# Reworked final phase: all residual chunks held in SBUF, adds shared between GpSimd and Vector, first and last chunks handled in halves

A Trainium2 kernel in raw Bass, reviewed for correctness before it was run.

## The reference

~~~python
import numpy as np
import jax
import jax.numpy as jnp
def _softmax(x, axis=-1):
    return jax.nn.softmax(x, axis=axis)
def _gelu(x):
    return jax.nn.gelu(x, approximate=True)
def _silu(x):
    return jax.nn.silu(x)
def _sigmoid(x):
    return jax.nn.sigmoid(x)
def _layernorm(x, axis=-1, eps=1e-05):
    m = jnp.mean(x, axis=axis, keepdims=True)
    v = jnp.var(x, axis=axis, keepdims=True)
    return (x - m) / jnp.sqrt(v + eps)
def _scatter_add(tgt, idx, src, axis=0):
    return tgt.at[idx].add(src)
def _segment_sum(src, seg, n):
    return jax.ops.segment_sum(src, seg, n)
kernel_name = 'mk_sandwich_d1_jaxref_r4_6f48b5'
def setup_inputs(seed: int=0):
    np.random.seed(seed)
    _w = jnp.asarray
    def _L0_attn_setup():
        import jax, jax.numpy as jnp
        import numpy as np
        D_MODEL, D_HIDDEN = (256, 512)
        B, L = (4, 1024)
        def _lin(x, w, b=None):
            y = jnp.einsum('bld,od->blo', x, w)
            return y if b is None else y + b
        def _depthwise_conv(x, conv_w, conv_b):
            lhs = jnp.transpose(x, (0, 2, 1))
            y = jax.lax.conv_general_dilated(lhs, conv_w, window_strides=(1,), padding=[(1, 1)], dimension_numbers=('NCH', 'OIH', 'NCH'), feature_group_count=D_MODEL)
            y = y + conv_b[None, :, None]
            return jnp.transpose(y, (0, 2, 1))
        key = jax.random.key(seed)
        ks = jax.random.split(key, 16)
        r = lambda k, shape, s: s * jax.random.normal(k, shape, dtype=jnp.float32)
        inp = {'x': r(ks[0], (B, L, D_MODEL), 1.0), 'w1': r(ks[1], (D_MODEL, D_MODEL), 0.02), 'w2': r(ks[2], (D_MODEL, D_MODEL), 0.02), 'w3': r(ks[3], (D_MODEL, D_MODEL), 0.02), 'conv_w': r(ks[4], (D_MODEL, 1, 3), 0.1), 'conv_b': r(ks[5], (D_MODEL,), 0.02), 'A_w': r(ks[6], (D_HIDDEN, D_MODEL), 0.001), 'A_b': jnp.ones((D_HIDDEN,), jnp.float32), 'B_w': r(ks[7], (D_HIDDEN, D_MODEL), 0.02), 'B_b': jnp.zeros((D_HIDDEN,), jnp.float32), 'C_w': r(ks[8], (D_MODEL, D_HIDDEN), 0.02), 'C_b': jnp.zeros((D_MODEL,), jnp.float32), 'D_w': r(ks[9], (D_MODEL, D_MODEL), 0.02), 'D_b': jnp.zeros((D_MODEL,), jnp.float32), 'dl_w': r(ks[10], (D_HIDDEN, D_MODEL), 0.001), 'dl_b': -5.0 * jnp.ones((D_HIDDEN,), jnp.float32)}
        return inp
    _L0_attn_in = _L0_attn_setup()
    def _L0_ffn_setup():
        import jax, jax.numpy as jnp
        import numpy as np
        B, S, D, F, E, K = (4, 512, 256, 1024, 8, 2)
        FS = 256
        LN_EPS = 1e-05
        def _swiglu(x, gu_w, dn_w):
            gate, up = jnp.split(x @ gu_w, 2, axis=-1)
            gate = jnp.clip(gate, -10.0, 10.0)
            return jax.nn.silu(gate) * up @ dn_w
        key = jax.random.key(seed)
        ks = jax.random.split(key, 6)
        s = 0.02
        return {'x': jax.random.normal(ks[0], (B, S, D), jnp.float32), 'ln_gamma': jnp.ones((D,), jnp.float32), 'ln_beta': jnp.zeros((D,), jnp.float32), 'router_w': jax.random.normal(ks[1], (D, E), jnp.float32) * s, 'gate_up_w': jax.random.normal(ks[2], (E, D, 2 * F), jnp.float32) * s, 'down_w': jax.random.normal(ks[3], (E, F, D), jnp.float32) * s, 'shared_gate_up_w': jax.random.normal(ks[4], (D, 2 * FS), jnp.float32) * s, 'shared_down_w': jax.random.normal(ks[5], (FS, D), jnp.float32) * s}
    _L0_ffn_in = _L0_ffn_setup()
    _d = {'L0_attn_x': _L0_attn_in['x'], 'L0_attn_w1': _L0_attn_in['w1'], 'L0_attn_w2': _L0_attn_in['w2'], 'L0_attn_w3': _L0_attn_in['w3'], 'L0_attn_conv_w': _L0_attn_in['conv_w'], 'L0_attn_conv_b': _L0_attn_in['conv_b'], 'L0_attn_A_w': _L0_attn_in['A_w'], 'L0_attn_A_b': _L0_attn_in['A_b'], 'L0_attn_B_w': _L0_attn_in['B_w'], 'L0_attn_B_b': _L0_attn_in['B_b'], 'L0_attn_C_w': _L0_attn_in['C_w'], 'L0_attn_C_b': _L0_attn_in['C_b'], 'L0_attn_D_w': _L0_attn_in['D_w'], 'L0_attn_D_b': _L0_attn_in['D_b'], 'L0_attn_dl_w': _L0_attn_in['dl_w'], 'L0_attn_dl_b': _L0_attn_in['dl_b'], 'L0_ffn_ln_gamma': _L0_ffn_in['ln_gamma'], 'L0_ffn_ln_beta': _L0_ffn_in['ln_beta'], 'L0_ffn_router_w': _L0_ffn_in['router_w'], 'L0_ffn_gate_up_w': _L0_ffn_in['gate_up_w'], 'L0_ffn_down_w': _L0_ffn_in['down_w'], 'L0_ffn_shared_gate_up_w': _L0_ffn_in['shared_gate_up_w'], 'L0_ffn_shared_down_w': _L0_ffn_in['shared_down_w']}
    _x0 = _d['L0_attn_x']
    _d['L0_attn_x'] = jax.random.normal(jax.random.fold_in(jax.random.key(seed), 1), (4, 1024, 256), dtype=_x0.dtype)
    del _x0
    return _d
def reference(L0_attn_x, L0_attn_w1, L0_attn_w2, L0_attn_w3, L0_attn_conv_w, L0_attn_conv_b, L0_attn_A_w, L0_attn_A_b, L0_attn_B_w, L0_attn_B_b, L0_attn_C_w, L0_attn_C_b, L0_attn_D_w, L0_attn_D_b, L0_attn_dl_w, L0_attn_dl_b, L0_ffn_ln_gamma, L0_ffn_ln_beta, L0_ffn_router_w, L0_ffn_gate_up_w, L0_ffn_down_w, L0_ffn_shared_gate_up_w, L0_ffn_shared_down_w):
    def _L0_attn_ref(x, w1, w2, w3, conv_w, conv_b, A_w, A_b, B_w, B_b, C_w, C_b, D_w, D_b, dl_w, dl_b):
        import jax, jax.numpy as jnp
        import numpy as np
        D_MODEL, D_HIDDEN = (256, 512)
        B, L = (4, 1024)
        def _lin(x, w, b=None):
            y = jnp.einsum('bld,od->blo', x, w)
            return y if b is None else y + b
        def _depthwise_conv(x, conv_w, conv_b):
            lhs = jnp.transpose(x, (0, 2, 1))
            y = jax.lax.conv_general_dilated(lhs, conv_w, window_strides=(1,), padding=[(1, 1)], dimension_numbers=('NCH', 'OIH', 'NCH'), feature_group_count=D_MODEL)
            y = y + conv_b[None, :, None]
            return jnp.transpose(y, (0, 2, 1))
        x = _lin(x, w1)
        x = _depthwise_conv(x, conv_w, conv_b)
        x = jax.nn.silu(x)
        x_delta = jax.nn.softplus(_lin(x, dl_w, dl_b))
        A_t = _lin(x, A_w, A_b)
        A_bar = jnp.exp(-x_delta * A_t)
        B_x = _lin(x, B_w, B_b)
        A_cum = jnp.cumprod(A_bar, axis=1)
        h = jnp.cumsum(B_x * A_cum, axis=1)
        ssm_out = _lin(h, C_w, C_b) + _lin(x, D_w, D_b)
        x_res = jax.nn.silu(_lin(ssm_out, w2))
        z = ssm_out * x_res
        out = ssm_out + _lin(z, w3)
        return out
    def _L0_ffn_ref(x, ln_gamma, ln_beta, router_w, gate_up_w, down_w, shared_gate_up_w, shared_down_w):
        import jax, jax.numpy as jnp
        import numpy as np
        B, S, D, F, E, K = (4, 512, 256, 1024, 8, 2)
        FS = 256
        LN_EPS = 1e-05
        def _swiglu(x, gu_w, dn_w):
            gate, up = jnp.split(x @ gu_w, 2, axis=-1)
            gate = jnp.clip(gate, -10.0, 10.0)
            return jax.nn.silu(gate) * up @ dn_w
        b, s, d = x.shape
        xf = x.reshape(-1, d)
        mu = jnp.mean(xf, axis=-1, keepdims=True)
        var = jnp.var(xf, axis=-1, keepdims=True)
        xn = (xf - mu) * jax.lax.rsqrt(var + LN_EPS) * ln_gamma + ln_beta
        logits = xn @ router_w
        probs = jax.nn.softmax(logits, axis=-1)
        topv, topi = jax.lax.top_k(probs, K)
        topv = topv / jnp.sum(topv, axis=-1, keepdims=True)
        comb = jnp.sum(jax.nn.one_hot(topi, E, dtype=xn.dtype) * topv[..., None], axis=1)
        out = jnp.zeros_like(xf)
        for e in range(E):
            out = out + comb[:, e:e + 1] * _swiglu(xn, gate_up_w[e], down_w[e])
        out = out + _swiglu(xn, shared_gate_up_w, shared_down_w)
        return out.reshape(b, s, d)
    x = L0_attn_x
    x = x + _layernorm(_L0_attn_ref(_layernorm(x, axis=-1), L0_attn_w1, L0_attn_w2, L0_attn_w3, L0_attn_conv_w, L0_attn_conv_b, L0_attn_A_w, L0_attn_A_b, L0_attn_B_w, L0_attn_B_b, L0_attn_C_w, L0_attn_C_b, L0_attn_D_w, L0_attn_D_b, L0_attn_dl_w, L0_attn_dl_b), axis=-1)
    x = x + _layernorm(_L0_ffn_ref(_layernorm(x, axis=-1), L0_ffn_ln_gamma, L0_ffn_ln_beta, L0_ffn_router_w, L0_ffn_gate_up_w, L0_ffn_down_w, L0_ffn_shared_gate_up_w, L0_ffn_shared_down_w), axis=-1)
    return x
_drawn_inputs = setup_inputs
def setup_inputs(seed=0):
    import zlib
    import numpy as np
    out = dict(_drawn_inputs(seed))
    spreads = {'L0_attn_A_b': (1.0, 0.2),
     'L0_attn_B_b': (0.0, 0.1),
     'L0_attn_C_b': (0.0, 0.1),
     'L0_attn_D_b': (0.0, 0.1),
     'L0_attn_dl_b': (-5.0, 0.2),
     'L0_ffn_ln_gamma': (1.0, 0.2),
     'L0_ffn_ln_beta': (0.0, 0.1)}
    factors = {'L0_attn_A_w': 52.368, 'L0_attn_D_w': 4.325, 'L0_attn_dl_w': 55.353}
    for name, (base, spread) in spreads.items():
        noise = np.random.default_rng([zlib.crc32(name.encode()), seed]).standard_normal(out[name].shape)
        drawn = base * np.exp(spread * noise) if base else spread * noise
        out[name] = jnp.asarray(drawn.astype(out[name].dtype))
    for name, factor in factors.items():
        out[name] = (out[name] * factor).astype(out[name].dtype)
    return out
~~~

## The kernel before

This version passed the check below.

Parts that the change does not touch are left out, as marked.

~~~python
import concourse.bass as bass
from concourse import mybir
from contextlib import ExitStack
F32 = mybir.dt.float32
F32R = mybir.dt.float32r
I32 = mybir.dt.int32
ALU = mybir.AluOpType
ACT = mybir.ActivationFunctionType
AX = mybir.AxisListType
P = 128
B, L, D, H = 4, 1024, 256, 512
E, F, FS, K = 8, 1024, 256, 2
T = B * L
DC, HC, FC, SC = D // P, H // P, F // P, FS // P
HALF = 512
HT = HALF // P
LT = L // P
TT = T // P
EPS = 1e-5
CLIP = 10.0
LINEAR = 16.0
DL_AT, A_AT, B_AT = 0, DC * H, DC * 2 * H
C_AT = DC * 3 * H
DD_AT = C_AT + HC * D
W_COLS = DD_AT + DC * D
W1_AT, W2_AT, W3_AT = 0, DC * D, 2 * DC * D
RT_AT = 3 * DC * D
F_COLS = RT_AT + DC * E
SGU_AT, SDN_AT = 0, DC * 2 * FS
S_COLS = SDN_AT + SC * D
V_CW, V_CB = 0, 3 * DC
V_AB = V_CB + DC
V_BB, V_DLB = V_AB + HC, V_AB + 2 * HC
V_CDB = V_DLB + HC
V_G, V_BE = V_CDB + 2 * DC, V_CDB + 3 * DC
V_COLS = V_BE + DC
G = 256
GT = G // P
NS = E - 1
NP = ((T * K + E * (P - 1)) // P - NS) // GT
SLOTS = NP + NS
LEAD, BODY, REPEATS = 5, 4, 6
CW = 4 * P + D
MAXG = T // G + 1
CAP = T + G
ROW = D + 4
ID, CODE, SECOND, MORE = D, D + 1, D + 2, D + 3
SPARE = E * CAP
WB = E * FC // B
WS = 3
R_AT = 16
H_AT, XNT_AT, FULL_AT = 146560, 162944, 220224
D_HI, D_LO, PAD = 0, D, 16
GU_HI, GU_LO = 2 * D + PAD, 2 * D + PAD + 4 * P
W_ROW, PLACE = GU_LO + 4 * P, 1600
XS = 5
def mixer(nc, x, w_e, w_s, weights, full, consts, shared, xs_dram, x1_dram, acc_dram, fill, vec, ident,
          tok_id, pad, zeros, neg_half, tables, group_expert, group_change, group_row, group_code, out):
    with ExitStack() as ctx:
        def sb(name, shape, dt=F32):
            return ctx.enter_context(nc.sbuf_tensor(name, shape, dt))
        def sem(name):
            return ctx.enter_context(nc.semaphore(name))
# ... lines 64 to 135 left out
        banks = [ctx.enter_context(nc.psum_tensor(f"bank{i}", [P, HALF], F32)) for i in range(8)]
# ... lines 137 to 179 left out
        def free(engine, what):
            if what == "x_ps":
                engine.wait_ge(yn_ready, 2 * B + 1)
            elif what == "gu_ps":
                engine.wait_ge(s_hid, 4 * B)
            elif what == "down_ps":
                engine.wait_ge(s_out, 4 * B)
                engine.wait_ge(slots_ready, B + 2)
            elif what == "xg":
                engine.wait_ge(s_done, 4 * B + 2)
                engine.wait_ge(cv_ready, 4 * B + 2)
            elif what == "gate":
                engine.wait_ge(xs_lo_ready, 4 * B)
                engine.wait_ge(plan_ready, 1)
            elif what == "tables":
                engine.wait_ge(plan_ready, 2)
            elif what == "x1":
                engine.wait_ge(x1_stored, 16 + 32 * B)
            elif what == "acc":
                engine.wait_ge(ends_cleared, 16 * (E + 2))
                for i in range(2):
                    for f in range(2):
                        engine.wait_ge(s_stored[i][f], 16 * sum(buf_of(k) == i for k in range(2 * B)))
        flat = lambda v: v.rearrange("p a b -> p (a b)")
        quad = lambda v: v.rearrange("p (a b c) -> p a b c", a=2, b=2)
        xs_flat = [flat(v[:, :, :]) for v in (xs_hi, xs_lo)]
        h_flat = [flat(v[:, :, :]) for v in h_lo]
        ring = [w_both[:, f * PLACE:f * PLACE + W_ROW] for f in range(FC - 3)] + [v[:, 0:W_ROW] for v in (h_flat[1], *xs_flat)]
        low_d = xs_flat[0][:, PAD:PAD + 2 * D]
        u_flat, cv_flat, x_flat = flat(u[:, :, :]), flat(cv[:, :, :]), flat(x_in[:, :, :])
        x_home = [flat(v[:, :, :])[:, 0:2 * DC * G] for v in h_hi]
        lo_at = (FC - 3) * PLACE + 16
        hg_home = [h_flat[0][:, 16 + i * G:16 + (i + 1) * G] for i in range(4)]
        hg_lo_home = [w_both[:, lo_at + i * G:lo_at + (i + 1) * G] for i in range(4)]
        by_tile = lambda v: v.rearrange("p (t d) -> p t d", d=D)
        acc = [by_tile(flat(xnt[:, k, :, :])) for k in range(XS)] + [by_tile(x_flat[:, k * TC * D:(k + 1) * TC * D]) for k in range(2)]
        acc += [by_tile(flat(s[:, :, :]))]
        e_flat = e_both[:, :, :, :].rearrange("p h s c -> p (h s c)")
        x1 = [by_tile(e_flat[:, k * TC * D:(k + 1) * TC * D]) for k in range(4)]
        homes = (ring, low_d, [v[:, :, 0:W_ROW] for v in single_ring], quad(u_flat[:, R_AT:R_AT + 2 * GT * ROW]), quad(x_home[0]), quad(x_home[1]),
                 u_flat[:, R_AT + 2 * GT * ROW:R_AT + 2 * GT * ROW + DC * G].rearrange("p (c g) -> p c g", g=G),
                 cv_flat[:, 0:4 * G].rearrange("p (i g) -> p i g", g=G),
                 hg_home, hg_lo_home,
                 quad(cv_flat[:, 4 * G:4 * G + 2 * GT * D]), acc, x1, flat(xr[:, :, :]))
        e_sync, e_gpsimd, e_tensor, e_scalar, e_vector = experts(
            nc, ctx, w_s, xs_dram, acc_dram, x1_dram, out, group_expert, group_change, group_row, group_code, vec, ident, neg_half,
            homes, banks, star, free)
        block = ctx.enter_context(nc.Block())
        raw_w = xnt[:, :, :, :].rearrange("p s c l -> p (s c l)")
        y_n = g[:, :, :].rearrange("p c l -> p (c l)").rearrange("p (t d) -> p t d", d=D)
        LINKS = 17 + 2 * K
        UNITS = [(half, j) for half in range(2) for j in range(HC)]
        NU = len(UNITS)
        ROUTER = (9, 12, 13, 14)
        xt = cv
        counts = banks[5][:, LT * E:(LT + 2) * E]
        hid = [t[:, :, :] for t in (h, delta)]
        sh = [[a_cum[:, :].rearrange("p (t d) -> p t d", d=D), bx[:, :].rearrange("p (t d) -> p t d", d=D)],
# ... lines 238 to 248 left out
        ORDER = {
            "sync":
                "x0/1 x1/1 n0/0 n1/0 xr0/0 n2/0 n3/0 n4/0 n5/0 n6/0 n7/0 n8/0 n9/0 n10/0 spare/0 n11/0 n12/0 n13/0 n14/0 n15/0 "
                "st0/0 n0/1 xr1/0 n1/1 sh/0 n2/1 x0/2 n3/1 n4/1 x1/2 n5/1 n6/1 st1/0 n7/1 n8/1 n9/1 n10/1 xr0/1 n11/1 n12/1 n13/1 "
                "x0/3 x1/3 n14/1 st0/1 n15/1 xr1/1 n0/2 sh/1 n1/2 n2/2 n3/2 n4/2 st1/1 n5/2 n6/2 xr0/2 n7/2 n8/2 n9/2 n10/2 n11/2 "
                "n12/2 n13/2 sh/2 st0/2 n14/2 xr1/2 n15/2 n0/3 n1/3 n2/3 n3/3 st1/2 n4/3 n5/3 xr0/3 n6/3 n7/3 n8/3 n9/3 st0/3 n10/3 "
# ... lines 255 to 329 left out
        def _(sp):
# ... lines 331 to 344 left out
            def store_x1(b, half):
                passed(x1_ready, b * 2 + half + 1)
                sp.dma_start(x1_dram[b, rows_of(half), :].rearrange("(t p) d -> p t d", p=P), xr[:, :, :]).then_inc(x1_stored, 16)
            def store_shared(k):
                for f in range(2):
                    rows = slice(k * HALF + f * 2 * P, k * HALF + (f + 1) * 2 * P)
                    sp.wait_ge(s_out, 2 * k + f + 1)
                    sp.dma_start(acc_dram[rows, :].rearrange("(t p) d -> p t d", p=P), sh_of(k)[f]).then_inc(s_stored[buf_of(k)][f], 16)
            def load_raw(c):
                sp.dma_start(e_raw[:, c % WS, :], w_e[c // FC, c % FC, :, :]).then_inc(e_raw_loaded[c % WS], 16)
            def halves(v):
                return v.rearrange("p (h c) -> p h c", h=2)
# ... lines 357 to 388 left out
            def spare_rows(b):
                sp.wait_ge(consts_made, 2)
                sp.dma_start(xs_dram[SPARE:SPARE + G, :].rearrange("(p m) d -> p (m d)", p=P), spare).then_inc(ends_cleared, 16)
                sp.wait_ge(start_made, 1)
                sp.dma_start(acc_dram[T:T + G, :].rearrange("(p m) d -> p (m d)", p=P), zeros[:, 0:GT * D]).then_inc(ends_cleared, 16)
            def next_x(b, half):
                passed(t1_done, (b - 1) * 4 + 2 * half + 2)
# ... lines 396 to 422 left out
        def _(pe):
# ... lines 424 to 481 left out
            def d_stage(b, half, d):
                k = b * 2 + half
                if d in (0, 1):
                    cols = slice(half * HALF, (half + 1) * HALF)
                    o = d
                    if o == 0:
                        pe.wait_ge(yn_ready, k + 1)
                        if k == 0:
                            pe.wait_ge(w_lo_ready, len(weights))
                        if half == 0:
                            pe.wait_ge(xs_lo_ready, 4 * b + 4)
# ... lines 493 to 588 left out
        def _(act):
# ... lines 590 to 663 left out
            def d_stage(b, half, d):
# ... lines 665 to 694 left out
                if d in (7, 8):
                    c = d - 7
                    act.wait_ge(t2_done, 2 * k + c + 1)
                    if k == 0:
                        act.wait_ge(w_lo_ready, len(weights))
                    nc.scalar.activation(xnt[:, k % XS, c, :], banks[5][:, :], ACT.Identity,
                                         bias=vec[:, V_BE + c:V_BE + c + 1],
# ... lines 702 to 1061 left out
        @block.gpsimd
        def _(pool):
            all_groups = e_gpsimd(pool)
            def root(rs, var, nm, minus_mean, order, count, ready):
                nc.gpsimd.tensor_tensor(rs, var, neg_half[:, 0:rs.shape[1]], ALU.pow).then_inc(order, 1)
                pool.wait_ge(order, count)
                nc.gpsimd.tensor_tensor(nm, minus_mean, rs, ALU.mult).then_inc(ready, 1)
            def make_tables(b):
                nc.gpsimd.iota(tok_id[:, :], pattern=[[P, TT]], base=0, channel_multiplier=1)
                nc.gpsimd.memset(pad[:, :, :], 0.0).then_inc(pad_set, 1)
                pool.wait_ge(pad_set, 1)
                for e in range(E):
                    nc.gpsimd.memset(start_row[:, e:e + 1], float(e * CAP))
                for j in range(MAXG):
                    nc.gpsimd.memset(limits[:, :, j:j + 1], float(j * G - 1))
                for j in range(NP):
                    nc.gpsimd.memset(number[:, j:j + 1], float(j))
                nc.gpsimd.iota(pad[:, :, ID:ID + 1].bitcast(I32), pattern=[[1, GT]], base=T, channel_multiplier=GT).then_inc(consts_made, 1)
            def x_root(b, half):
                tiles = slice(half * HT, (half + 1) * HT)
                pool.wait_ge(mv_ready, 2 * b + half + 1)
                root(rs[:, tiles], ve[:, tiles], nm[:, tiles], mv[:, tiles, 0], root_a, 2 * b + half + 1, rs_ready)
            def h_remainder(b, n):
                half, j = UNITS[n]
                pool.wait_ge(h_hi_ready, b * NU + n + 1)
                nc.gpsimd.tensor_tensor(h_lo[half][:, j, :], h[:, n % 2, :], h_hi[half][:, j, :],
                                        ALU.subtract).then_inc(h_lo_ready, 1)
            def d_stage(b, half, d):
                k = b * 2 + half
                if d == 5:
                    pool.wait_ge(mv2_ready, k + 1)
                    root(rs2[:, :], ve2[:, :], nm2[:, :], mv2[:, 0:HT, 0], root_d, k * 2 + 1, rs2_ready)
                if d == 6:
                    pool.wait_ge(mv3_ready, k + 1)
                    root(rs4[:, :], ve4[:, :], nm4[:, :], mv2[:, HT:2 * HT, 0], root_d, k * 2 + 2, rs4_ready)
                if d >= 12:
                    t = d - 12
                    if t == 0:
                        pool.wait_ge(slots_ready, round_of(b, half)[0] + 2)
                        pool.sem_inc(pool_seen, 1)
                    for m in range(K):
                        nc.gpsimd.indirect_dma_start(
                            out=xs_dram, out_offset=bass.IndirectOffsetOnAxis(ap=slot_now[:, half, t, m:m + 1], axis=0),
                            in_=n2[:, half, t, :], in_offset=None).then_inc(scattered[half], 16)
            nc.gpsimd.memset(ident[:, :], 0.0)
            nc.gpsimd.memset(before[:, :], 1.0).then_inc(before_set, 1)
            pool.wait_ge(before_set, 1)
            nc.gpsimd.affine_select(out=ident[:, :], in_=ident[:, :], compare_op=ALU.not_equal, fill=1.0,
                                    base=0, pattern=[[-1, P]], channel_multiplier=1).then_inc(consts_made, 1)
# ... lines 1111 to 1114 left out
            pool.sem_inc(w3_done, 4)
            pool.sem_inc(x1_stored, 16)
            pool.wait_ge(start_made, 1)
            run("gpsimd", {"m": x_root, "tab": make_tables, "lo": h_remainder, "d": d_stage})
            all_groups()
TC = 4
NC = TT // TC
def token_rows(dram):
    return dram.rearrange("b l d -> (b l) d").rearrange("(c t p) d -> c p t d", t=TC, p=P)
def experts(nc, ctx, w_s, xs_dram, acc_dram, x1_dram, out, group_expert, group_change, group_row, group_code, vec, ident, neg_half,
            homes, banks, star, free):
    def sb(name, shape, dt=F32):
        return ctx.enter_context(nc.sbuf_tensor(name, shape, dt))
    def sem(name):
        return ctx.enter_context(nc.semaphore(name))
    LAG = 3
    ring, low_d, w_single, rows, xg_hi, xg_lo, xg_f, gate, hg_hi, hg_lo, y, acc, x1, small = homes
    gu_hi, gu_lo = [[v[:, at:at + 4 * P] for v in ring] for at in (GU_HI, GU_LO)]
    d_hi, d_lo = [[(low_d if f == FC - 2 else v)[:, at:at + D] for f, v in enumerate(ring)] for at in (D_HI, D_LO)]
    by_chunk = lambda v: v.rearrange("p (m c k) -> p c m k", m=2, c=DC)
    places = [v[:, k, :] for v in w_single for k in range(v.shape[1])]
    gus_hi, gus_lo = [[by_chunk(v[:, at:at + 4 * P]) for v in places] for at in (GU_HI, GU_LO)]
    ds_hi, ds_lo = [[v[:, at:at + D] for v in places] for at in (D_HI, D_LO)]
    ids = sb("ids", [P, 2, GT], I32)
    part = sb("part", [P, GT])
    share = sb("share", [P, 2, GT])
    meta_steps, meta_ready, seen = sem("meta_steps"), sem("meta_ready"), sem("waits_seen")
    cells = NC * TC
    st = small[:, 0:6 * cells].rearrange("p (c t k) -> p c t k", c=NC, k=6)
    mv = small[:, 6 * cells:8 * cells].rearrange("p (c t k) -> p c t k", c=NC, k=2)
    ve, rs, nm = [small[:, (8 + i) * cells:(9 + i) * cells].rearrange("p (c t) -> p c t", c=NC) for i in range(3)]
    acc_loaded = [sem(f"f_loaded{c}") for c in range(NC)]
    order, aggregated, moments = sem("f_order"), sem("f_aggregated"), sem("f_moments")
    rooted, rs_ready, normed = sem("f_rooted"), sem("f_rs_ready"), sem("f_normed")
    x1_moved, out_added = sem("x1_moved"), sem("out_added")
    sum_ready, sum_stored = sem("sum_ready"), sem("sum_stored")
    gu_ps, down_ps = banks[0:2], [banks[2:4], banks[4:6]]
    x_ps = [banks[6][:, c * G:(c + 1) * G] for c in range(DC)]
    turned_ps = [banks[7][:, k * G:(k + 1) * G] for k in range(2)]
    single_loaded, h_turned = sem("single_loaded"), sem("h_turned")
    loaded = [sem(f"chunk_loaded{f}") for f in range(FC)]
    rows_loaded = [sem(f"x_rows_loaded{i}") for i in range(2)]
    x_turned, x_hi_ready, x_f_ready, x_lo_ready = sem("x_turned"), sem("x_hi_ready"), sem("x_f_ready"), sem("x_lo_ready")
    gu_done, down_done = sem("e_gu_done"), sem("e_down_done")
    clipped, silu_ready, h_ready = sem("e_clipped"), sem("e_silu"), sem("e_h_ready")
    h_hi_ready, h_lo_ready, y_ready = sem("e_h_hi"), sem("e_h_lo"), sem("e_y_ready")
    y_added = [sem(f"y_added{i}") for i in range(2)]
    def slots(eng, turn, first=0):
        loop = LEAD if first <= LEAD else first
        for n in range(first, loop):
            turn(0, n)
        with eng.Fori(0, (LEAD + BODY * REPEATS - loop) // BODY) as i:
            for n in range(loop, loop + BODY):
                turn(i, n)
        for n in range(LEAD + BODY * REPEATS, SLOTS):
            turn(0, n)
    def sync(sp):
        def next_rows(i, n):
# ... lines 1173 to 1179 left out
        def load_chunk(f, e, **cond):
            if f == FC - 2:
                sp.dma_start(low_d.bitcast(F32), w_s[e, f, :, 0:2 * D], **cond).then_inc(loaded[f], 16)
                sp.dma_start(ring[f][:, GU_HI:W_ROW].bitcast(F32), w_s[e, f, :, GU_HI:W_ROW], **cond).then_inc(loaded[f], 16)
                return
            sp.dma_start(ring[f].bitcast(F32), w_s[e, f, :, :], **cond).then_inc(loaded[f], 16)
        def load_singles(part, e, wanted):
            first = sum(v.shape[1] for v in w_single[0:part])
            to = w_single[part].bitcast(F32)
            sp.dma_start(to, w_s[e, first:first + to.shape[1], :, :].rearrange("f p c -> p f c"), cond=wanted).then_inc(single_loaded, 16)
        def turn(i, n):
            if single(n):
                if n + 1 < SLOTS:
# ... lines 1193 to 1197 left out
            to_come = NP + before(i, n, ones_at)
            loads_single = n % BODY in (2, 3) and single(n + BODY - n % BODY)
            for f in range(FC):
                sp.wait_ge(down_done, before(i, last, steps_at) + f + 1 + FC)
                if f == FC - 2 and single(n - 1):
                    next_rows(i, n)
                load_chunk(f, e, cond=new)
                if f == 0 and not single(n - 1):
                    next_rows(i, n)
                if loads_single and f == 0:
                    e_single = sp.value_load(group_expert[0:1, bass.ds(to_come, 1)], min_val=0, max_val=E - 1)
                    flag = to_come + (0 if n % BODY == 2 else NS)
                    wanted = sp.value_load(group_change[0:1, bass.ds(flag, 1)], min_val=0, max_val=1)
                    if n > BODY:
                        sp.wait_ge(down_done, before(i, n - n % BODY, steps_at) + FC // 2 + FC)
                if loads_single and f < len(w_single):
                    load_singles(f, e_single, wanted)
        def first_rows(b, par=0):
            row = sp.value_load(star[0:1, 1 + par:2 + par], min_val=0, max_val=SPARE)
            sp.dma_start(rows[:, par, :, :], xs_dram[bass.ds(row, G), :].rearrange("(t p) d -> p t d", p=P)
                         ).then_inc(rows_loaded[par], 16)
        def first_weights():
            e = sp.value_load(star[0:1, 0:1], min_val=0, max_val=E - 1)
            for f in range(FC):
                load_chunk(f, e)
        def others():
            def move_x1(c):
                if c % 2 == 0:
                    sp.dma_start(token_rows(out)[c, :, :, :], token_rows(x1_dram)[c, :, :, :]).then_inc(x1_moved, 16)
                else:
                    sp.dma_start(x1[c // 2], token_rows(x1_dram)[c, :, :, :]).then_inc(x1_moved, 16)
            free(sp, "x1")
            move_x1(0)
            free(sp, "tables")
            for c in range(1, NC):
                turn(0, c + 1)
                move_x1(c)
            slots(sp, turn, NC + 1)
            for par in range(2):
                sp.wait_ge(rows_loaded[par], 16 * before(0, SLOTS, same_at[par]))
            for par in range(2):
                sp.wait_ge(y_added[par], 16 * before(0, SLOTS, adds_at[par]))
            for c in range(NC):
                sp.dma_start(acc[c], acc_dram[c * TC * P:(c + 1) * TC * P, :].rearrange("(t p) d -> p t d", p=P)
                             ).then_inc(acc_loaded[c], 16)
            for c in range(1, NC, 2):
                sp.wait_ge(sum_ready, c // 2 + 1)
                sp.dma_start(token_rows(out)[c, :, :, :], acc[c]).then_inc(sum_stored, 16)
            sp.wait_ge(sum_stored, 16 * (NC // 2))
            sp.wait_ge(out_added, 16 * (NC // 2))
        return first_rows, first_weights, lambda: next_rows(0, 1), others
    def gpsimd(pool):
        def add_y(i, n):
            par = n % 2
            pool.wait_ge(y_ready, before(i, n, one) + 3)
            if n > 0:
                pool.wait_ge(y_added[1 - par], before(i, n, adds_at[1 - par]) * 16)
            pool.sem_inc(seen, 1)
            for t in range(1 if single(n) else GT):
                nc.gpsimd.indirect_dma_start(
                    out=acc_dram, out_offset=bass.IndirectOffsetOnAxis(ap=ids[:, par, t:t + 1], axis=0),
                    in_=y[:, par, t, :], in_offset=None, compute_op=ALU.add).then_inc(y_added[par], 16)
        def rest():
            free(pool, "acc")
            slots(pool, add_y)
            def root(c):
                pool.wait_ge(moments, c + 1)
                nc.gpsimd.tensor_tensor(rs[:, c, :], ve[:, c, :], neg_half[:, 0:TC], ALU.pow).then_inc(rooted, 1)
                pool.wait_ge(rooted, c + 1)
                nc.gpsimd.tensor_tensor(nm[:, c, :], mv[:, c, :, 0], rs[:, c, :], ALU.mult).then_inc(rs_ready, 1)
            def add_out(c):
                if c == 0:
                    pool.wait_ge(x1_moved, 16 * NC)
                pool.wait_ge(normed, c + 1)
                nc.gpsimd.dma_start(token_rows(out)[c, :, :, :], acc[c], accum_op=ALU.add).then_inc(out_added, 16)
            root(0)
            root(1)
            for c in range(2, NC):
                root(c)
                if c % 2 == 0:
                    add_out(c - 2)
            add_out(NC - 2)
        return rest
    def tensor(pe):
        def turn_rows(i, n, c):
            par = n % 2
            if c == 0:
                pe.wait_ge(rows_loaded[par], before(i, n, same_at[par]) * 16 + 16)
                if n == 0:
                    free(pe, "x_ps")
            pe.wait_ge(x_f_ready, c + 1 if n == 0 else before(i, n, one) * DC + 1)
            for t in range(1 if single(n) else GT):
                k = nc.tensor.transpose(x_ps[c][:, t * P:(t + 1) * P], rows[:, par, t, c * P:(c + 1) * P], ident[:, :])
            k.then_inc(x_turned, 1)
        def gate_up(i, n, f):
            par = n % 2
            parts = 32 if f == FC - 2 else 16
            pe.wait_ge(loaded[f], parts if n == 0 else before(i, n, pair_at) * parts)
            if f == 0:
                pe.wait_ge(x_lo_ready, before(i, n, one) * DC + DC)
            pe.wait_ge(h_ready, before(i, n, steps_at) + f + 1)
            for m, at in enumerate((0, 2 * P)):
                out = gu_ps[f % 2][:, m * G:(m + 1) * G]
                for c in range(DC):
                    cols = slice(at + c * P, at + (c + 1) * P)
                    nc.tensor.matmul(out, gu_hi[f][:, cols], xg_hi[:, par, c, :], start=c == 0, stop=False)
                    nc.tensor.matmul(out, gu_hi[f][:, cols], xg_lo[:, par, c, :], start=False, stop=False)
                    k = nc.tensor.matmul(out, gu_lo[f][:, cols], xg_hi[:, par, c, :], start=False, stop=c == DC - 1)
            k.then_inc(gu_done, 1)
        def gate_up_single(i, n, j):
            par = n % 2
            if j == 0:
                pe.wait_ge(single_loaded, before(i, n, ones_at) * (32 * len(w_single)) + 32 * len(w_single))
                pe.wait_ge(x_lo_ready, before(i, n, one) * DC + DC)
            pe.wait_ge(h_ready, before(i, n, steps_at) + j + 1)
            for half in range(2):
                f = 2 * j + half
# ... lines 1315 to 1321 left out
        def turn_single(i, n, j):
            pe.wait_ge(h_ready, before(i, n, steps_at) + j + 1 + 2)
            pe.wait_ge(h_lo_ready, before(i, n, steps_at) + j)
            for half in range(2):
                part = slice(half * P, (half + 1) * P)
                k = nc.tensor.transpose(turned_ps[j % 2][:, part], gate[:, j, part], ident[:, :])
            k.then_inc(h_turned, 1)
        def down(i, n, f):
            par = n % 2
            pe.wait_ge(h_lo_ready, before(i, n, steps_at) + f + 1)
            if f == 0:
                pe.wait_ge(y_ready, before(i, n, one) + 1)
# ... lines 1334 to 1340 left out
            else:
                for t in range(GT):
# ... lines 1343 to 1346 left out
                    k = nc.tensor.matmul(out, hg_lo[f % 4][:, toks], d_hi[f], start=False, stop=f == FC - 1)
            k.then_inc(down_done, 1)
        def late(i, n, f):
            m, back = step_back(n, f, 2)
# ... lines 1351 to 1353 left out
            if m >= 0:
                down(i, m, back)
        def turn(i, n):
            if n == 1:
                free(pe, "down_ps")
# ... lines 1359 to 1375 left out
    def scalar(act):
# ... lines 1377 to 1385 left out
        def h_high(i, n, f):
            if single(n):
                act.wait_ge(h_turned, before(i, n, ones_at) * (FC // 2) + f + 1)
                nc.scalar.activation(hg_hi[f], turned_ps[f % 2], ACT.Copy).then_inc(h_hi_ready, 1)
            else:
                act.wait_ge(h_ready, before(i, n, steps_at) + f + 1 + 2)
                nc.scalar.activation(hg_hi[f % 4], gate[:, f % 4, :], ACT.Copy).then_inc(h_hi_ready, 1)
        def late(i, n, f):
            m, back = step_back(n, f, 2)
            if m >= 0 and single(m):
                h_high(i, m, back)
            m, back = step_back(n, f, 1)
            if m >= 0 and not single(m):
                h_high(i, m, back)
        def turn(i, n):
            for f in range(steps_at(n)):
                late(i, n, f)
                act.wait_ge(clipped, before(i, n, steps_at) + f + 1)
                nc.scalar.activation(gate[:, f % 4, :], gate[:, f % 4, :], ACT.Silu).then_inc(silu_ready, 1)
                if f in ((0, 1) if single(n) else (2, 5)) and n + 1 < SLOTS:
                    rows_hi(i, n + 1, int(f in (1, 5)))
        def first_hi(b, c):
            if c == 0:
                free(act, "xg")
            rows_hi(0, 0, c)
        def rest():
            act.sem_inc(down_done, FC)
            slots(act, turn)
            for f in range(2):
                late(0, SLOTS, f)
            for c in range(NC):
                act.wait_ge(rs_ready, c + 1)
                for t in range(TC):
                    i = nc.scalar.activation(acc[c][:, t, :], acc[c][:, t, :], ACT.Identity, bias=nm[:, c, t:t + 1],
                                             scale=rs[:, c, t:t + 1])
                i.then_inc(normed, 1)
        return first_hi, rest
    def vector(dve):
        def rows_lo(i, n, c):
            par, width = n % 2, P if single(n) else G
            dve.wait_ge(x_f_ready, before(i, n, one) * DC + c + 2)
            nc.vector.tensor_tensor(xg_lo[:, par, c, 0:width], xg_f[:, c, 0:width], xg_hi[:, par, c, 0:width],
                                    ALU.subtract).then_inc(x_lo_ready, 1)
        def copy_y(i, n):
            par = n % 2
            dve.wait_ge(down_done, before(i, n, steps_at) + steps_at(n) + FC)
            for t in range(1 if single(n) else GT):
                k = nc.vector.tensor_scalar(y[:, par, t, :], down_ps[par][t][:, 0:D], share[:, par, t:t + 1], None, ALU.mult)
            k.then_inc(y_ready, 1)
        def weigh(i, n):
            par = n % 2
            meta = lambda at: rows[:, par, :, at:at + 1].rearrange("p t k -> p (t k)")
            dve.wait_ge(rows_loaded[par], before(i, n, same_at[par]) * 16 + 16)
            if n >= 2:
                dve.wait_ge(y_added[par], before(i, n, adds_at[par]) * 16)
            nc.vector.scalar_tensor_tensor(out=part[:, :], in0=meta(CODE), scalar=group_code[:, bass.ds(table_at(i, n), 1)],
                                           in1=meta(MORE), op0=ALU.is_equal, op1=ALU.mult).then_inc(meta_steps, 1)
            nc.vector.tensor_copy(ids[:, par, :], meta(ID).bitcast(I32))
            dve.wait_ge(meta_steps, before(i, n, one) + 1)
            nc.vector.tensor_tensor(share[:, par, :], part[:, :], meta(SECOND), ALU.add).then_inc(meta_ready, 1)
        def h_low(i, n, f):
            dve.wait_ge(h_hi_ready, before(i, n, steps_at) + f + 1)
            whole = turned_ps[f % 2] if single(n) else gate[:, f % 4, :]
            nc.vector.tensor_tensor(hg_lo[f % 4], whole, hg_hi[f % 4], ALU.subtract).then_inc(h_lo_ready, 1)
        def late(i, n, f):
            m, back = step_back(n, f, 2)
            if m >= 0 and single(m):
                h_low(i, m, back)
            m, back = step_back(n, f, 1)
            if m >= 0 and not single(m):
                h_low(i, m, back)
        def turn(i, n, plan_singles):
            for f in range(steps_at(n)):
                if single(n):
# ... lines 1460 to 1462 left out
                else:
                    half, gate_ps, up_ps = gate[:, f % 4, :], gu_ps[f % 2][:, 0:G], gu_ps[f % 2][:, G:2 * G]
                dve.wait_ge(gu_done, before(i, n, steps_at) + f + 1)
                nc.vector.tensor_scalar(half, gate_ps, CLIP, -CLIP, ALU.min, ALU.max).then_inc(clipped, 1)
                late(i, n, f)
                dve.wait_ge(silu_ready, before(i, n, steps_at) + f + 1)
                nc.vector.tensor_tensor(half, up_ps, half, ALU.mult).then_inc(h_ready, 1)
                if n == 0:
                    plan_singles(f)
                if f == (0 if single(n) else 2):
                    weigh(i, n)
                if f == LAG and n > 0:
                    copy_y(i, n - 1)
                if f in ((1, 2) if single(n) else (3, 6)) and n + 1 < SLOTS:
                    rows_lo(i, n + 1, int(f in (2, 6)))
        def seeds():
            dve.sem_inc(x_f_ready, 1)
            dve.sem_inc(h_ready, 2)
            dve.sem_inc(y_ready, 2)
        def first_lo(b, c):
            rows_lo(0, 0, c)
        def rest(plan_singles):
            free(dve, "gate")
            slots(dve, lambda i, n: turn(i, n, plan_singles))
            for f in range(2):
                late(0, SLOTS, f)
            copy_y(0, SLOTS - 1)
            def moments_of(c):
                dve.wait_ge(acc_loaded[c], 16)
                for t in range(TC):
                    i = nc.vector.bn_stats(st[:, c, t, :], acc[c][:, t, :])
                i.then_inc(order, 1)
                dve.wait_ge(order, c + 1)
                dve.sem_inc(seen, 1)
                for t in range(TC):
                    i = nc.vector.bn_aggr(mv[:, c, t, :], st[:, c, t, :])
                i.then_inc(aggregated, 1)
                dve.wait_ge(aggregated, c + 1)
                nc.vector.tensor_scalar(mv[:, c, :, 0], mv[:, c, :, 0], -1.0, None, ALU.mult)
                nc.vector.tensor_scalar(ve[:, c, :], mv[:, c, :, 1], 1.0, EPS, ALU.mult, ALU.add).then_inc(moments, 1)
            def add_x1(c):
                if c == 1:
                    dve.wait_ge(x1_moved, 16 * NC)
                dve.wait_ge(normed, c + 1)
                nc.vector.tensor_tensor(acc[c], acc[c], x1[c // 2], ALU.add).then_inc(sum_ready, 1)
            for c in range(NC):
                moments_of(c)
                if c % 2 == 1 and c > 1:
                    add_x1(c - 2)
            add_x1(NC - 1)
        return seeds, first_lo, rest
    return sync, gpsimd, tensor, scalar, vector
def single(n):
    return (0 < n < LEAD + BODY * REPEATS and n % BODY == 0)
def steps_at(n):
    return FC // 2 if single(n) else FC
def one(n):
    return 1
def ones_at(n):
    return int(single(n))
def pair_at(n):
    return int(not single(n))
same_at = [lambda n, par=par: int(n % 2 == par) for par in range(2)]
adds_at = [lambda n, par=par: (1 if single(n) else GT) * int(n % 2 == par) for par in range(2)]
def before(i, n, per_slot):
    total = sum(per_slot(m) for m in range(n))
    if isinstance(i, int):
        return total
    return i * sum(per_slot(m) for m in range(LEAD, LEAD + BODY)) + total
def table_at(i, n):
    return before(i, n, ones_at) + NP if single(n) else before(i, n, pair_at)
def step_back(n, f, lag):
    if f >= lag:
        return (n, f - lag) if n < SLOTS else (-1, 0)
    return (n - 1, steps_at(n - 1) + f - lag) if n > 0 else (-1, 0)
def program(nc, d, out):
    scratch = lambda name, shape: nc.dram_tensor(name, shape, F32, kind="Internal").ap()
    x1_dram = scratch("x1_scratch", (B, L, D))
    xs_dram = scratch("xs_scratch", (SPARE + G, ROW))
    acc_dram = scratch("acc_scratch", (T + G, D))
    w_s = scratch("w_split", (E, FC, P, W_ROW))
    with ExitStack() as ctx:
        def sb(name, shape, dt=F32):
            return ctx.enter_context(nc.sbuf_tensor(name, shape, dt))
# ... lines 1547 to 1567 left out
def kernel(**inputs):
# ... lines 1569 to 1583 left out
    d = {k: nc.dram_tensor(k, v.shape, mybir.dt.from_np(v.dtype), kind="ExternalInput").ap() for k, v in arrays.items()}
    out = nc.dram_tensor("out", (B, L, D), F32, kind="ExternalOutput").ap()
# ... lines 1586 to 1588 left out
~~~

## The change

The last phase normalises eight 512-token chunks of the expert output and adds the residual x1. This version loads all eight x1 chunks into SBUF, four into the old expert-split buffer and four into mixer buffers (`g`, `w_sh`, `n2`) after slot 29. Accumulating DMAs into `out` thereby become plain adds, divided as `POOL_ADDS` and `DVE_ADDS`. Chunk 0 is loaded in two halves and chunk 7 is normalised, added and stored in two halves, to shorten the start and the tail.

~~~diff
--- before.py
+++ after.py
@@ -38,9 +38,11 @@
 GT = G // P
 NS = E - 1
 NP = ((T * K + E * (P - 1)) // P - NS) // GT
 SLOTS = NP + NS
+POOL_ADDS, DVE_ADDS = (0, 2, 5), (1, 3, 4, 6, 7)
 LEAD, BODY, REPEATS = 5, 4, 6
+PAST = LEAD + BODY * REPEATS + 1
 CW = 4 * P + D
 MAXG = T // G + 1
 CAP = T + G
 ROW = D + 4
@@ -215,8 +217,10 @@
         acc = [by_tile(flat(xnt[:, k, :, :])) for k in range(XS)] + [by_tile(x_flat[:, k * TC * D:(k + 1) * TC * D]) for k in range(2)]
         acc += [by_tile(flat(s[:, :, :]))]
         e_flat = e_both[:, :, :, :].rearrange("p h s c -> p (h s c)")
         x1 = [by_tile(e_flat[:, k * TC * D:(k + 1) * TC * D]) for k in range(4)]
+        n2_flat = n2[:, :, :, :].rearrange("p h t d -> p (h t d)")
+        x1 += [by_tile(flat(g[:, :, :])), by_tile(w_sh[:, 0:TC * D]), by_tile(n2_flat[:, 0:TC * D]), by_tile(n2_flat[:, TC * D:2 * TC * D])]
         homes = (ring, low_d, [v[:, :, 0:W_ROW] for v in single_ring], quad(u_flat[:, R_AT:R_AT + 2 * GT * ROW]), quad(x_home[0]), quad(x_home[1]),
                  u_flat[:, R_AT + 2 * GT * ROW:R_AT + 2 * GT * ROW + DC * G].rearrange("p (c g) -> p c g", g=G),
                  cv_flat[:, 0:4 * G].rearrange("p (i g) -> p i g", g=G),
                  hg_home, hg_lo_home,
@@ -1145,9 +1149,9 @@
     ve, rs, nm = [small[:, (8 + i) * cells:(9 + i) * cells].rearrange("p (c t) -> p c t", c=NC) for i in range(3)]
     acc_loaded = [sem(f"f_loaded{c}") for c in range(NC)]
     order, aggregated, moments = sem("f_order"), sem("f_aggregated"), sem("f_moments")
     rooted, rs_ready, normed = sem("f_rooted"), sem("f_rs_ready"), sem("f_normed")
-    x1_moved, out_added = sem("x1_moved"), sem("out_added")
+    x1_moved, pool_sums = sem("x1_moved"), sem("pool_sums")
     sum_ready, sum_stored = sem("sum_ready"), sem("sum_stored")
     gu_ps, down_ps = banks[0:2], [banks[2:4], banks[4:6]]
     x_ps = [banks[6][:, c * G:(c + 1) * G] for c in range(DC)]
     turned_ps = [banks[7][:, k * G:(k + 1) * G] for k in range(2)]
@@ -1221,31 +1225,40 @@
             for f in range(FC):
                 load_chunk(f, e)
         def others():
             def move_x1(c):
-                if c % 2 == 0:
-                    sp.dma_start(token_rows(out)[c, :, :, :], token_rows(x1_dram)[c, :, :, :]).then_inc(x1_moved, 16)
-                else:
-                    sp.dma_start(x1[c // 2], token_rows(x1_dram)[c, :, :, :]).then_inc(x1_moved, 16)
+                sp.dma_start(x1[c], token_rows(x1_dram)[c, :, :, :]).then_inc(x1_moved, 16)
+            def turn_and_move(i, n):
+                turn(i, n)
+                if n > PAST and NC // 2 + n - PAST - 1 < NC:
+                    if n == PAST + 1:
+                        sp.wait_ge(down_done, before(0, PAST, steps_at) + FC)
+                    move_x1(NC // 2 + n - PAST - 1)
             free(sp, "x1")
             move_x1(0)
             free(sp, "tables")
-            for c in range(1, NC):
+            for c in range(1, NC // 2):
                 turn(0, c + 1)
                 move_x1(c)
-            slots(sp, turn, NC + 1)
+            slots(sp, turn_and_move, NC // 2 + 1)
             for par in range(2):
                 sp.wait_ge(rows_loaded[par], 16 * before(0, SLOTS, same_at[par]))
             for par in range(2):
                 sp.wait_ge(y_added[par], 16 * before(0, SLOTS, adds_at[par]))
             for c in range(NC):
-                sp.dma_start(acc[c], acc_dram[c * TC * P:(c + 1) * TC * P, :].rearrange("(t p) d -> p t d", p=P)
-                             ).then_inc(acc_loaded[c], 16)
-            for c in range(1, NC, 2):
-                sp.wait_ge(sum_ready, c // 2 + 1)
-                sp.dma_start(token_rows(out)[c, :, :, :], acc[c]).then_inc(sum_stored, 16)
-            sp.wait_ge(sum_stored, 16 * (NC // 2))
-            sp.wait_ge(out_added, 16 * (NC // 2))
+                rows_of_chunk = acc_dram[c * TC * P:(c + 1) * TC * P, :].rearrange("(t p) d -> p t d", p=P)
+                for part in ((slice(0, TC // 2), slice(TC // 2, TC)) if c == 0 else (slice(0, TC),)):
+                    sp.dma_start(acc[c][:, part, :], rows_of_chunk[:, part, :]).then_inc(acc_loaded[c], 16)
+            for c in range(NC):
+                if c in POOL_ADDS:
+                    sp.wait_ge(pool_sums, POOL_ADDS.index(c) + 1)
+                elif c < NC - 1:
+                    sp.wait_ge(sum_ready, DVE_ADDS.index(c) + 1)
+                for k, part in enumerate((slice(0, TC // 2), slice(TC // 2, TC)) if c == NC - 1 else (slice(0, TC),)):
+                    if c == NC - 1:
+                        sp.wait_ge(sum_ready, len(DVE_ADDS) + k)
+                    sp.dma_start(token_rows(out)[c][:, part, :], acc[c][:, part, :]).then_inc(sum_stored, 16)
+            sp.wait_ge(sum_stored, 16 * (NC + 1))
         return first_rows, first_weights, lambda: next_rows(0, 1), others
     def gpsimd(pool):
         def add_y(i, n):
             par = n % 2
@@ -1264,20 +1277,16 @@
                 pool.wait_ge(moments, c + 1)
                 nc.gpsimd.tensor_tensor(rs[:, c, :], ve[:, c, :], neg_half[:, 0:TC], ALU.pow).then_inc(rooted, 1)
                 pool.wait_ge(rooted, c + 1)
                 nc.gpsimd.tensor_tensor(nm[:, c, :], mv[:, c, :, 0], rs[:, c, :], ALU.mult).then_inc(rs_ready, 1)
-            def add_out(c):
-                if c == 0:
-                    pool.wait_ge(x1_moved, 16 * NC)
+            def add_x1(c):
                 pool.wait_ge(normed, c + 1)
-                nc.gpsimd.dma_start(token_rows(out)[c, :, :, :], acc[c], accum_op=ALU.add).then_inc(out_added, 16)
-            root(0)
-            root(1)
-            for c in range(2, NC):
+                nc.gpsimd.tensor_tensor(acc[c], acc[c], x1[c], ALU.add).then_inc(pool_sums, 1)
+            pool.wait_ge(x1_moved, 16 * NC)
+            for c in range(NC):
                 root(c)
-                if c % 2 == 0:
-                    add_out(c - 2)
-            add_out(NC - 2)
+                if c - 2 in POOL_ADDS:
+                    add_x1(c - 2)
         return rest
     def tensor(pe):
         def turn_rows(i, n, c):
             par = n % 2
@@ -1417,9 +1426,10 @@
                 act.wait_ge(rs_ready, c + 1)
                 for t in range(TC):
                     i = nc.scalar.activation(acc[c][:, t, :], acc[c][:, t, :], ACT.Identity, bias=nm[:, c, t:t + 1],
                                              scale=rs[:, c, t:t + 1])
-                i.then_inc(normed, 1)
+                    if t == TC - 1 or (c == NC - 1 and t == TC // 2 - 1):
+                        i.then_inc(normed, 1)
         return first_hi, rest
     def vector(dve):
         def rows_lo(i, n, c):
             par, width = n % 2, P if single(n) else G
@@ -1489,28 +1499,33 @@
             copy_y(0, SLOTS - 1)
             def moments_of(c):
                 dve.wait_ge(acc_loaded[c], 16)
                 for t in range(TC):
+                    if c == 0 and t == TC // 2:
+                        dve.wait_ge(acc_loaded[c], 32)
                     i = nc.vector.bn_stats(st[:, c, t, :], acc[c][:, t, :])
                 i.then_inc(order, 1)
                 dve.wait_ge(order, c + 1)
-                dve.sem_inc(seen, 1)
                 for t in range(TC):
                     i = nc.vector.bn_aggr(mv[:, c, t, :], st[:, c, t, :])
                 i.then_inc(aggregated, 1)
                 dve.wait_ge(aggregated, c + 1)
                 nc.vector.tensor_scalar(mv[:, c, :, 0], mv[:, c, :, 0], -1.0, None, ALU.mult)
                 nc.vector.tensor_scalar(ve[:, c, :], mv[:, c, :, 1], 1.0, EPS, ALU.mult, ALU.add).then_inc(moments, 1)
             def add_x1(c):
-                if c == 1:
+                if c == DVE_ADDS[0]:
                     dve.wait_ge(x1_moved, 16 * NC)
-                dve.wait_ge(normed, c + 1)
-                nc.vector.tensor_tensor(acc[c], acc[c], x1[c // 2], ALU.add).then_inc(sum_ready, 1)
+                for k, part in enumerate((slice(0, TC // 2), slice(TC // 2, TC)) if c == NC - 1 else (slice(0, TC),)):
+                    dve.wait_ge(normed, c + 1 + k)
+                    nc.vector.tensor_tensor(acc[c][:, part, :], acc[c][:, part, :], x1[c][:, part, :], ALU.add).then_inc(sum_ready, 1)
+            added = 0
             for c in range(NC):
                 moments_of(c)
-                if c % 2 == 1 and c > 1:
-                    add_x1(c - 2)
-            add_x1(NC - 1)
+                if c > 1 and added < len(DVE_ADDS) and DVE_ADDS[added] < c:
+                    add_x1(DVE_ADDS[added])
+                    added += 1
+            for c in DVE_ADDS[added:]:
+                add_x1(c)
         return seeds, first_lo, rest
     return sync, gpsimd, tensor, scalar, vector
 def single(n):
     return (0 < n < LEAD + BODY * REPEATS and n % BODY == 0)
~~~

## The check

The check is the build for the chip, then a run in the instruction-level simulator with its race detector on. The run must end, and the outputs must be finite and agree with the reference within bounds. The ways it can end:

A. it passes
B. a data race: two accesses to the same memory (SBUF, PSUM or DRAM) that nothing orders, a PSUM bank conflict among them
C. a semaphore race: a wait that different increments can meet, or an increment or clear that is not ordered with a wait and can change what the wait sees
D. deadlock or hang: instructions wait on each other for ever, whether the build finds the cycle, the simulator stops, or the run times out
E. NaN or inf turns up in an output or on the way
F. wrong values: finite, but they differ from the reference by more than the check allows
G. a read of memory that was never written or still holds another tile's data, or an access out of bounds
H. the build refuses the kernel: no space, an operand or instruction that the hardware rules do not allow, or a check of the builder such as low-precision accumulation
I. the chip stops the program with an error

## The review, before the run

**Numbers.** NP = 32, SLOTS = 39, NC = 8, and the loop ends before n = 29, so PAST = 30. The singles are slots 4, 8, …, 28.

**Sync slot coverage.** Turns 2, 3 and 4 are unrolled. `slots(sp, turn_and_move, 5)` then gives loop = 5, six trips over n = 5..8, and n = 29..38 after the loop. No turn is lost. `before` grows by 28 steps per trip for every base n ≥ 1, so `last` and `n - n % BODY` still resolve correctly. Safe.

**Late x1 moves.** n = 31..34 move chunks 4..7. The wait `before(0, PAST, steps_at) + FC` covers every down step through slot 29, the `FC` being ACT's seed. The last single weights load at n = 27 and are read by slot 28, so any overlap with that ring is closed. Mixer reads of `w_sh` precede this on PE, and those of `g` on PE and Vector. The scatter from `n2` should already be complete, because sync has loaded those rows. `n2` rows are 260 wide, so 2080 columns hold both 1024-column pieces.

**Early x1 moves.** `move_x1(0)` now writes `x1[0]` in `e_flat` before `free(sp, "tables")`. Before, it went straight to `out`. Safety relies on the split-weight stores having been waited for before `first_weights` reads `w_s`. This is likely, but those lines are left out.

**Dtypes.** `x1[c]` is a plain SP DMA without a bitcast, so `w_sh` must be F32. Its declaration is not shown.

**Counts in the tail.**
- `sum_ready`: DVE adds in the order 1, 3, 4, 6, 7, giving 1..4 and then 5 and 6 for the two halves. Sync waits for 1..4, then `len(DVE_ADDS) + k` = 5 and 6.
- `pool_sums`: chunks 0, 2 and 5 are added after roots 2, 4 and 7. Sync waits for 1, 2 and 3.
- `normed`: 1..7, then 8 and 9 for the halves of chunk 7. All increments come from ACT, in order.
- `sum_stored`: nine stores against a wait for 16·9, which is the total.
- `x1_moved`: eight moves, and both readers wait for all 128.
- No cycle: `root(c)` needs `moments` of c and, from the wait ahead of the loop, the total of `x1_moved`, whose moves sync issues before the tail; and every add follows roots already issued. Removing `sem_inc(seen)` from DVE leaves the `order` wait in place.

**Least trusted: the load of chunk 0.** Sync now issues two DMAs back to back. Each ends in `.then_inc(acc_loaded[c], 16)` with c = 0, and nothing waits between them. DVE does `dve.wait_ge(acc_loaded[c], 16)` and reads tiles 0 and 1. Only at `t == TC // 2` does it wait for 32.

The count 16 does not identify the first DMA. The second can supply all 16, or the two can supply a mixture such as 9 + 7. The Trainium skill's page "DMA: Bandwidth & Descriptors" says completion is not FIFO per issuing engine, and that two in-flight DMAs sharing a semaphore can satisfy the earlier threshold before the earlier data has landed. `bn_stats` on tile 0 is therefore not ordered after the DMA that writes tile 0. The wait for 32 is sound but comes too late for those two reads.

The rest of the visible code avoids this shape. `acc_loaded` has one semaphore per chunk, `s_stored` has one per buffer and half, and `loaded[FC - 2]` takes two DMAs but is waited on only at multiples of 32. `x1_moved` is only ever waited on at its total. This is the one visible intermediate threshold over two unordered DMA completions. A race detector should reject the wait even if the simulated completion order gives correct numbers. A second semaphore for the second half would close it.

**Numerics.** The same values are added in fp32 and every chunk of `out` is stored once. No new NaN source appears if the loads are ordered.

Chances: A 0.18, B 0.10, C 0.61, D 0.02, E 0.01, F 0.01, G 0.02, H 0.04, I 0.01.

Forecast: C.

## The result

The version failed with a semaphore race.

~~~text
SemaphoreRace: DVE (I-13440) waits for semaphore $212 f_loaded0 >= 16, which can be met by SP (I-3296) (incremented it to 16) and also by SP (I-3297) (incremented it to 32): on hardware the wait may pass after either.
~~~

## The repair

A later version passed the same check. Against the failing version:

~~~diff
--- before.py
+++ after.py
@@ -1239,22 +1239,21 @@
             for c in range(1, NC // 2):
                 turn(0, c + 1)
                 move_x1(c)
             slots(sp, turn_and_move, NC // 2 + 1)
             for par in range(2):
                 sp.wait_ge(rows_loaded[par], 16 * before(0, SLOTS, same_at[par]))
             for par in range(2):
                 sp.wait_ge(y_added[par], 16 * before(0, SLOTS, adds_at[par]))
             for c in range(NC):
-                rows_of_chunk = acc_dram[c * TC * P:(c + 1) * TC * P, :].rearrange("(t p) d -> p t d", p=P)
-                for part in ((slice(0, TC // 2), slice(TC // 2, TC)) if c == 0 else (slice(0, TC),)):
-                    sp.dma_start(acc[c][:, part, :], rows_of_chunk[:, part, :]).then_inc(acc_loaded[c], 16)
-            for c in range(NC):
+                sp.dma_start(acc[c], acc_dram[c * TC * P:(c + 1) * TC * P, :].rearrange("(t p) d -> p t d", p=P)
+                             ).then_inc(acc_loaded[c], 16)
+            for c in (0, 1, 2, 3, 4, 6, 7, 5):
                 if c in POOL_ADDS:
                     sp.wait_ge(pool_sums, POOL_ADDS.index(c) + 1)
                 elif c < NC - 1:
                     sp.wait_ge(sum_ready, DVE_ADDS.index(c) + 1)
                 for k, part in enumerate((slice(0, TC // 2), slice(TC // 2, TC)) if c == NC - 1 else (slice(0, TC),)):
                     if c == NC - 1:
                         sp.wait_ge(sum_ready, len(DVE_ADDS) + k)
                     sp.dma_start(token_rows(out)[c][:, part, :], acc[c][:, part, :]).then_inc(sum_stored, 16)
             sp.wait_ge(sum_stored, 16 * (NC + 1))
@@ -1278,20 +1277,21 @@
                 nc.gpsimd.tensor_tensor(rs[:, c, :], ve[:, c, :], neg_half[:, 0:TC], ALU.pow).then_inc(rooted, 1)
                 pool.wait_ge(rooted, c + 1)
                 nc.gpsimd.tensor_tensor(nm[:, c, :], mv[:, c, :, 0], rs[:, c, :], ALU.mult).then_inc(rs_ready, 1)
             def add_x1(c):
                 pool.wait_ge(normed, c + 1)
                 nc.gpsimd.tensor_tensor(acc[c], acc[c], x1[c], ALU.add).then_inc(pool_sums, 1)
             pool.wait_ge(x1_moved, 16 * NC)
             for c in range(NC):
                 root(c)
-                if c - 2 in POOL_ADDS:
+                if c in (2, 4):
                     add_x1(c - 2)
+            add_x1(5)
         return rest
     def tensor(pe):
         def turn_rows(i, n, c):
             par = n % 2
             if c == 0:
                 pe.wait_ge(rows_loaded[par], before(i, n, same_at[par]) * 16 + 16)
                 if n == 0:
                     free(pe, "x_ps")
             pe.wait_ge(x_f_ready, c + 1 if n == 0 else before(i, n, one) * DC + 1)
@@ -1494,42 +1494,38 @@
         def rest(plan_singles):
             free(dve, "gate")
             slots(dve, lambda i, n: turn(i, n, plan_singles))
             for f in range(2):
                 late(0, SLOTS, f)
             copy_y(0, SLOTS - 1)
             def moments_of(c):
                 dve.wait_ge(acc_loaded[c], 16)
                 for t in range(TC):
-                    if c == 0 and t == TC // 2:
-                        dve.wait_ge(acc_loaded[c], 32)
                     i = nc.vector.bn_stats(st[:, c, t, :], acc[c][:, t, :])
                 i.then_inc(order, 1)
                 dve.wait_ge(order, c + 1)
                 for t in range(TC):
                     i = nc.vector.bn_aggr(mv[:, c, t, :], st[:, c, t, :])
                 i.then_inc(aggregated, 1)
                 dve.wait_ge(aggregated, c + 1)
                 nc.vector.tensor_scalar(mv[:, c, :, 0], mv[:, c, :, 0], -1.0, None, ALU.mult)
                 nc.vector.tensor_scalar(ve[:, c, :], mv[:, c, :, 1], 1.0, EPS, ALU.mult, ALU.add).then_inc(moments, 1)
             def add_x1(c):
                 if c == DVE_ADDS[0]:
                     dve.wait_ge(x1_moved, 16 * NC)
                 for k, part in enumerate((slice(0, TC // 2), slice(TC // 2, TC)) if c == NC - 1 else (slice(0, TC),)):
                     dve.wait_ge(normed, c + 1 + k)
                     nc.vector.tensor_tensor(acc[c][:, part, :], acc[c][:, part, :], x1[c][:, part, :], ALU.add).then_inc(sum_ready, 1)
-            added = 0
             for c in range(NC):
                 moments_of(c)
-                if c > 1 and added < len(DVE_ADDS) and DVE_ADDS[added] < c:
-                    add_x1(DVE_ADDS[added])
-                    added += 1
-            for c in DVE_ADDS[added:]:
+                if c in (2, 4):
+                    add_x1(c - 1)
+            for c in (4, 6, 7):
                 add_x1(c)
         return seeds, first_lo, rest
     return sync, gpsimd, tensor, scalar, vector
 def single(n):
     return (0 < n < LEAD + BODY * REPEATS and n % BODY == 0)
 def steps_at(n):
     return FC // 2 if single(n) else FC
 def one(n):
     return 1
~~~

## Which parts matter

Each of these was run through the same check:

- the repair without its part at lines 1287 to 1289 (from `if c - 2 in POOL_ADDS:`) of the failing version: passed the check
- the repair without its part at lines 1520 to 1526 (from `added = 0`) of the failing version: passed the check
- only the part of the repair at lines 1248 to 1251 (from `rows_of_chunk = acc_dram[c * TC * P:(c + 1) * TC * P, :].rearrange("(t`) of the failing version: deadlocked ("DeadlockException: Deadlock detected! / simulate(): machine quiescent with 41 timeline(s) still parked — deadlock: /   core 0 I-10315: parked on SemWait { wait: SyncWait { sync_type: semaphore, id: 224, ant_name: Some("f_rs_ready"), wait_mode: sem_ge_imm, wait_value: Some(1), wait_reg: None }, receive_overhead_ns: 8 }")
- the repair without its part at lines 1503 to 1504 (from `if c == 0 and t == TC // 2:`) of the failing version: deadlocked ("DeadlockException: Deadlock detected! / simulate(): machine quiescent with 41 timeline(s) still parked — deadlock: /   core 0 I-10315: parked on SemWait { wait: SyncWait { sync_type: semaphore, id: 224, ant_name: Some("f_rs_ready"), wait_mode: sem_ge_imm, wait_value: Some(1), wait_reg: None }, receive_overhead_ns: 8 }")
- only the part of the repair at lines 1287 to 1289 (from `if c - 2 in POOL_ADDS:`) of the failing version: failed with a semaphore race, as before
- only the part of the repair at lines 1503 to 1504 (from `if c == 0 and t == TC // 2:`) of the failing version: failed with a semaphore race, as before

## Why

**The fault.** In the failing version, sync loads chunk 0 of the accumulator in two halves. The inner loop over `part` runs `sp.dma_start(acc[c][:, part, :], rows_of_chunk[:, part, :]).then_inc(acc_loaded[c], 16)` twice for c = 0. Nothing waits between the two transfers, and both raise the same semaphore, `f_loaded0`.

Vector opens `moments_of(0)` with `dve.wait_ge(acc_loaded[c], 16)` and runs `bn_stats` on tiles 0 and 1. Only before tile 2 does it reach `dve.wait_ge(acc_loaded[c], 32)`.

The first wait is meant to say that the first half has landed. Two unordered increments of 16 feed it, so the value 16 does not say which transfer it came from. The message states this: the wait for `f_loaded0 >= 16` "can be met by SP (I-3296) (incremented it to 16) and also by SP (I-3297) (incremented it to 32)". The wait for 32 is sound, because 32 is the total, but it comes after the reads of tiles 0 and 1.

**What removes it.** Two parts of the repair are needed together.

- Lines 1248 to 1251 become one `dma_start` of the whole `acc[c]` per chunk. `acc_loaded[0]` then has a single increment of 16, so the wait for 16 means that the whole chunk is there.
- Lines 1503 to 1504 drop the wait for 32, which a single increment of 16 can never meet.

The runs confirm the pairing. Dropping the wait for 32 alone left the semaphore race. The single load alone deadlocked, and so did the repair without lines 1503 to 1504.

That deadlock follows from code order. In Vector's program the wait for 32 stands before the third `bn_stats`, and so before the increment of `moments`. In GpSimd's program `pool.wait_ge(moments, c + 1)` stands before the increment of `rs_ready`. ScalarE's `act.wait_ge(rs_ready, c + 1)` with c = 0 is the parked wait on `f_rs_ready` for 1. So ScalarE waits for GpSimd, GpSimd waits for Vector, and Vector waits for 16 further counts that no instruction supplies. The message prints only the `f_rs_ready` wait; the other two links are read from the code.

This is a cure rather than a silenced check: every read of chunk 0 now follows the only transfer that fills it. The cost is that statistics on chunk 0 no longer start after half a load.

**What is unrelated.**

- The GpSimd rewrite at lines 1287 to 1289 emits the same sequence as before: chunk 0 after root 2, chunk 2 after root 4, chunk 5 after root 7. The repair passed without it.
- The Vector rewrite at lines 1520 to 1526 keeps the order 1, 3, 4, 6, 7 and moves the add of 4 behind all the moments; the adds of 6 and 7 already stood there. The repair passed without it.
- The new store order `(0, 1, 2, 3, 4, 6, 7, 5)` lies in the same part as the single load, so it was not tested apart. Its waits are on `pool_sums` and `sum_ready`, not on `acc_loaded`.

**Not settled.** The two needed parts without both rewrites were not run. Neither was a version that keeps the halves and gives the second its own semaphore, nor one that waits for 32 before tile 0. No run shows whether the failing version's values would have been right.

## On a chip

It could do harm on a chip: the Trainium skill's page "DMA: Bandwidth & Descriptors" says that two DMAs in flight on one semaphore can fill an earlier threshold with the later one's engine completions, and reports stale partitions read in that way on trn2. Here some partitions of tiles 0 and 1 could still hold old bytes when `bn_stats` reads them, which would give those tokens a wrong mean and variance. No chip run of this kernel is shown.

## The review in hindsight

The review named the cause and the letter. The deciding step was asking which transfer the value 16 identifies: "The count 16 does not identify the first DMA." It also saw that the later wait for 32 could not protect tiles 0 and 1, and it expected rejection even if the simulated values came out right.

One detail is too strong. The review says "The second can supply all 16". Both halves span 128 partitions and leave from the same SP queue, so by the DMA page's rule each uses all 16 engines. An engine's increment lands only after that engine's earlier writes. Sixteen increments from the second half alone would therefore imply that the first half had landed. The harmful case on a chip is the other one it gave, "a mixture such as 9 + 7", where fast engines count twice before slow ones count once.

Its proposed second semaphore fits the evidence but was not run. The repair went back to one transfer instead.

## What to carry to other kernels

When one load is split into pieces so that work can start early, and nothing waits between the pieces, check that every piece with a wait of its own also has a semaphore of its own. A threshold below the total of several unordered DMA increments names no particular transfer. When the pieces are merged again, change every wait that counted them in the same edit: here the single load with the old wait for 32 deadlocked.
